# A change to a kernel

A Trainium2 kernel in raw Bass. Each change is traced through the code before it is run; then its result is given, and at the end why.

## The inputs

The reference program's inputs, by name, type and shape:

~~~text
x: float32 [3125, 128]
src: int32 [103125]
dst: int32 [103125]
edge_attr_32: float32 [103125, 32]
L0_gnn_Wq: float32 [256, 128]
L0_gnn_bq: float32 [256]
L0_gnn_Wk: float32 [256, 128]
L0_gnn_bk: float32 [256]
L0_gnn_Wv: float32 [256, 128]
L0_gnn_bv: float32 [256]
L0_gnn_We: float32 [256, 32]
L0_gnn_Wskip: float32 [128, 128]
L0_gnn_bskip: float32 [128]
L0_gnn_ln1_g: float32 [128]
L0_gnn_ln1_b: float32 [128]
L0_gnn_W1: float32 [256, 128]
L0_gnn_b1: float32 [256]
L0_gnn_W2: float32 [128, 256]
L0_gnn_b2: float32 [128]
L0_gnn_ln2_g: float32 [128]
L0_gnn_ln2_b: float32 [128]
L1_gnn_W0: float32 [128, 256]
L1_gnn_as0: float32 [4, 64]
L1_gnn_ad0: float32 [4, 64]
L1_gnn_b0: float32 [256]
L1_gnn_W1: float32 [256, 256]
L1_gnn_as1: float32 [4, 64]
L1_gnn_ad1: float32 [4, 64]
L1_gnn_b1: float32 [256]
L1_gnn_W2: float32 [256, 128]
L1_gnn_as2: float32 [4, 32]
L1_gnn_ad2: float32 [4, 32]
L1_gnn_b2: float32 [128]
L2_gnn_base_w_src: float32 [128, 128]
L2_gnn_spline_w_src: float32 [128, 128, 11]
L2_gnn_base_w_dst: float32 [128, 128]
L2_gnn_spline_w_dst: float32 [128, 128, 11]
L2_gnn_double_attn: float32 [1, 4, 32]
L2_gnn_bias: float32 [128]
L2_gnn_prelu_a: float32 []
L3_gnn_Wq: float32 [4, 128, 32]
L3_gnn_Wk: float32 [4, 128, 32]
L3_gnn_Wv: float32 [4, 128, 32]
~~~

## The kernel

This version passes the check below. Parts that the changes do not touch are left out, as marked.

~~~python
from contextlib import ExitStack
import numpy as np
import concourse.bass as bass
from concourse import mybir
F32 = mybir.dt.float32
I32 = mybir.dt.int32
BF16 = mybir.dt.bfloat16
ALU = mybir.AluOpType
ACT = mybir.ActivationFunctionType
X = mybir.AxisListType.X
P = 128
N = 3125
E = 103125
# ... lines 14 to 17 left out
G = 5
NG = NB // G
# ... lines 20 to 34 left out
QK = 4
# ... lines 36 to 39 left out
HALO = GE + 2
# ... lines 41 to 50 left out
    def sb(self, name, shape, dt=F32, stack=None):
        return (stack or self.keep).enter_context(self.nc.sbuf_tensor(name, shape, dt))
    def dram(self, name, shape, dt=F32):
        return self.nc.dram_tensor(name, shape, dt, kind="Internal").ap()
class Phase:
# ... lines 56 to 65 left out
    def sb(self, name, shape, dt=F32):
        return self.stack.enter_context(self.nc.sbuf_tensor(f"{self.name}_{name}", shape, dt))
    def ps(self, name, shape, dt=F32):
        return self.stack.enter_context(self.nc.psum_tensor(f"{self.name}_{name}", shape, dt))
    def close(self):
# ... lines 71 to 74 left out
        first = 0
        for i in range(1, len(numbers) + 1):
            if i == len(numbers) or numbers[i] != numbers[i - 1] + 1:
                self.nc.gpsimd.sem_clear(range(numbers[first], numbers[i - 1] + 1))
                first = i
# ... lines 80 to 83 left out
        self.eng, self.sem, self.steps, self.k, self.base, self.first = eng, sem, steps, 0, 0, steps is None
# ... lines 85 to 96 left out
    def link(self, ins):
        self.k += 1
        ins.then_inc(self.sem, 1)
        self.eng.wait_ge(self.sem, self.base + self.k)
# ... lines 101 to 105 left out
def reuse(eng, sem, i, per_step=1):
    if not (isinstance(i, int) and i == 0):
        eng.wait_ge(sem, i * per_step)
def behind(eng, sem, value):
    if not (isinstance(value, int) and value <= 0):
        eng.wait_ge(sem, value)
def bcast(ap, shape, axis):
    return ap.unsqueeze(axis).to_broadcast(shape)
def prepare(c, T, x_in, heads_in, dst_rows, pairs, W, table, spare):
# ... lines 115 to 126 left out
    before = ph.sb("before", [NB, 1])
# ... lines 128 to 134 left out
    S = ph.sb("S", [P, NB + 1])
# ... lines 136 to 150 left out
    gp = ph.sb("gp", [P, QK, HALO, 2], I32)
# ... lines 152 to 161 left out
    pt = ph.ps("pt", [P, 8, 512])
# ... lines 163 to 167 left out
    with nc.Block() as block:
        @block.gpsimd
        def _(g):
# ... lines 171 to 191 left out
        def _(sp):
# ... lines 193 to 201 left out
            rows = d_pen.rearrange("(k q u) e -> u q k e", k=QK, u=2)
            for u in range(2):
                sp.dma_start(rows[u], penf[:, :, u * P:u * P + P + 1]).then_inc(s("pen_out"), 16)
# ... lines 205 to 221 left out
        def _(pe):
# ... lines 223 to 225 left out
            pe.transpose(pt[:, 7, 0:NB], beginB[:], T.ident[0:NB, 0:NB]).then_inc(s("begin_ps"), 1)
            for i in range(3):
                node_in.tensor(pe, i)
            for n, (tag, of) in enumerate((("relf", relf), ("srcf", srcf), ("later", later))):
                pe.wait_ge(s(tag), 1)
                for u in range(2):
                    bank = 5 + (2 * n + u) % 3
# ... lines 233 to 245 left out
        def _(v):
# ... lines 247 to 300 left out
            v.nop(nofuse=True).then_inc(s("meta"), 1)
# ... lines 302 to 311 left out
            v.tensor_copy(srcf[:], gp[:, :, 1:GE + 1, 0]).then_inc(s("srcf"), 1)
# ... lines 313 to 353 left out
        def _(a):
# ... lines 355 to 378 left out
def message_pass(c, T, name, kind, H, C, W, F, table, nd, acc, attr=None, att=None, ring=None, own_to=None):
# ... lines 380 to 446 left out
    with nc.Block() as block:
        @block.gpsimd
        def _(gp):
            for ch in range(NCH):
                r = ch % RING
                gp.wait_ge(s("ix"), ch + 1)
                for g in range(SIZES[ch]):
                    if ch >= RING:
                        gp.wait_ge(s("scat"), BASE[ch - RING] + g + 1)
# ... lines 456 to 463 left out
        def _(sp):
            def landed(ch):
                for g in range(SIZES[ch]):
                    sp.wait_ge(s(f"got{ch % RING * GC + g}"), 32 * (ch // RING) + 32)
                sp.nop(nofuse=True).then_inc(s("chunk_in"), 1)
# ... lines 469 to 473 left out
            def attributes(ch, r, g):
                n = BASE[ch] + g
                first = sp.value_load(T.e0[0:1, bass.ds(n, 1)], min_val=0, max_val=E)
# ... lines 477 to 552 left out
        def _(v):
# ... lines 554 to 614 left out
            def messages(i, r, g):
# ... lines 616 to 619 left out
                rows = ring[:, r, 2 * g:2 * g + 2, :]
                if gatv2:
                    rows = rows.rearrange("p u (h c) -> p u h c", h=H)
# ... lines 623 to 628 left out
                v.tensor_tensor(val, val, bcast(w, [P, 2, H, C + 1], 3), ALU.mult).then_inc(s("msg"), 1)
# ... lines 630 to 637 left out
            def shrink_sums(ch):
# ... lines 639 to 645 left out
                else:
                    here = acc[:, bass.ds(block_of, 1), :].rearrange("p o (h c) -> p (o h) c", h=H)
                    v.tensor_tensor(here, here, bcast(shrink[:], [P, H, F // H], 2), ALU.mult).then_inc(s("shrunk"), 1)
                v.wait_ge(s("shrunk"), ch + 1)
            def node_maxima(ch, r, at):
# ... lines 651 to 706 left out
                if at == 7:
# ... lines 708 to 710 left out
                    if gat:
                        v.tensor_tensor(low_own[:], own[:], maxima, ALU.subtract).then_inc(s("low"), 1)
                    v.tensor_tensor(low[:], base, maxima, ALU.subtract).then_inc(s("low"), 1)
                    v.tensor_tensor(delta[:], by_head(runs[:, 0, 0:HT])[:, :, 0], by_head(maxima[0:1])[:, :, 0],
                                    ALU.subtract).then_inc(s("delta"), 1)
# ... lines 716 to 791 left out
        def _(pe):
# ... lines 793 to 829 left out
            def scatter(i, r, g):
# ... lines 831 to 841 left out
                for u in range(2):
                    rows = msgs[:, m % 2, u, :] if conv else ring[:, r, 2 * g + u, W - F:W]
                    last = pe.matmul(sc_ps[:, m % SCB, 0:F], which[:, u, :], rows, start=(u == 0), stop=(u == 1))
                last.then_inc(s("scat"), 1)
            def node_maxima(ch, r, at):
                if at == 0:
# ... lines 848 to 855 left out
                    pe.transpose(mx_ps[0:HT, V_T:V_T + P], lg[:, r if conv else 0, :], T.ident[:]).then_inc(s("v_T"), 1)
                if at == 2:
# ... lines 858 to 860 left out
                    pe.transpose(row_of(1), bwd[:, 0:1], T.ident[0:HT, 0:HT]).then_inc(s("rows_T"), 1)
# ... lines 862 to 867 left out
                if at == 6:
                    pe.wait_ge(s("whole"), ch + 1)
                    pe.nop(nofuse=True)
                    pe.transpose(mx_ps[:, WHOLE:WHOLE + HT], whole[:], T.ident[0:HT, 0:HT]).then_inc(s("whole_T"), 1)
# ... lines 872 to 876 left out
            def all_maximum(ch, at):
                if at == 0:
                    pe.wait_ge(s("by_v"), ch + 1)
                    pe.nop(nofuse=True)
                    pe.transpose(mx_ps[0:1, 0:P], top1[:], T.ident[:]).then_inc(s("v_T"), 1)
# ... lines 882 to 906 left out
        def _(a):
# ... lines 908 to 934 left out
            def widened(n):
# ... lines 936 to 939 left out
                a.copy(ohT[:, n % 2], turned[:, n // RG % RB, n % RG]).then_inc(s("ohT"), 1)
            def indices(ch, r):
                a.copy(ixb[:, r, 0:2 * SIZES[ch]], T.src[:, bass.ds(2 * BASE[ch], 2 * SIZES[ch])]).then_inc(s("ix"), 1)
            def tile_passes(ch):
                a.copy(pen[:], T.pen[0:HT, bass.ds(ch, 1), :].rearrange("p o e -> p (o e)")).then_inc(s("passes"), 1)
# ... lines 945 to 947 left out
            def weights(ch, r):
# ... lines 949 to 958 left out
                if gatv2:
                    a.activation(ring[:, r, 0:ct, :].rearrange("p t (h c) -> p t h c", h=H)[:, :, :, C],
                                 lg[:, 0, 0:H * ct].rearrange("p (t h) -> p t h", h=H), ACT.Exp,
                                 bias=T.level[:, ch, 0:1]).then_inc(s("p"), 1)
# ... lines 963 to 996 left out
class Dense:
    def __init__(self, c, T, name, acc=None, ph=None, pt=None):
        self.c, self.T, self.nc = c, T, c.nc
        self.ph = ph or Phase(c, name)
        self.s, self.sb = self.ph.sem, self.ph.sb
        self.pt = self.ph.ps("pt", [P, 8, 512]) if pt is None else pt
        self.small = self.sb("small", [P, 3, G])
        self.cen = self.sb("cen", [P, G, P])
        self.stats = self.sb("stats", [P, G, 6])
        self.mv = self.sb("mv", [P, G, 2])
# ... lines 1007 to 1011 left out
    def norm_vector(self, v, ch, i, src, out, tag, relu=False, gain=None, shift=None):
        s, small, cen, stats, mv = self.s, self.small, self.cen, self.stats, self.mv
# ... lines 1014 to 1016 left out
        v.nop(nofuse=True)
# ... lines 1018 to 1020 left out
        v.tensor_scalar(small[:, 1, :], mv[:, :, 1], LN_EPS, None, ALU.add).then_inc(s(f"{tag}_var"), 1)
# ... lines 1022 to 1028 left out
        for j in range(G):
            rstd = small[:, 2, j:j + 1]
            if gain is None:
                last = v.tensor_scalar(out[:, j, :], cen[:, j, :], rstd, 0.0, ALU.mult, ALU.max)
            else:
                last = v.scalar_tensor_tensor(out[:, j, :], cen[:, j, :], rstd, shift[:], ALU.mult, ALU.add)
# ... lines 1035 to 1040 left out
class NodeIn:
    def __init__(self, c, T, ph, pt, W, table, spare):
        self.d = Dense(c, T, "in", ph=ph, pt=pt)
        self.T, self.W, self.s, self.pt, self.table = T, W, ph.sem, pt, table
        sb = ph.sb
# ... lines 1046 to 1051 left out
    def weights(self, sp):
        for t, w in ((self.wq, "L0_Wq"), (self.bq, "L0_bq"), (self.kx, "L0_kx")):
            sp.dma_start(t[:], self.W[w]).then_inc(self.s("weights_in"), 16)
    def td_part(self, i, j):
        return self.T.nd322[:, i * G:(i + 1) * G, j * 322:(j + 1) * 322]
    def widen_vector(self, v):
        v.wait_ge(self.s("weights_in"), 48)
        v.tensor_copy(self.bq_wide, bcast(self.bq[:], [P, 2, P], 2)).then_inc(self.s("bq_wide"), 1)
    def fold_tensor(self, pe):
        s, pt = self.s, self.pt
        pe.wait_ge(s("weights_in"), 48)
# ... lines 1063 to 1069 left out
        s, pt = self.s, self.pt
# ... lines 1071 to 1073 left out
    def norm(self, v, ch, i):
        s, d = self.s, self.d
        if i > 1:
            v.wait_ge(s(f"h_out{i % 2}"), 16 * (i // 2))
            v.wait_ge(s("hT_ps"), i - 1)
        d.norm_vector(v, ch, i, d.group(self.T.xs, i), self.h[:, i % 2], "ln").then_inc(s("h"), 1)
    def td_vector(self, v, i):
# ... lines 1081 to 1084 left out
        v.tensor_tensor(self.rest[:, i % 2], self.pt[:, 0:G, 0:322], bcast(self.b[:], [P, G, 322], 1), ALU.add
                        ).then_inc(s("td"), 1)
    def gpsimd(self, gp, i):
        s = self.s
        rest = self.rest[:, i % 2]
        gp.wait_ge(s("td_first"), i + 1)
        gp.tensor_tensor(rest, rest, self.td_part(i, 0), ALU.subtract).then_inc(s("td_rest"), 1)
        gp.wait_ge(s("td_second"), i + 1)
        gp.tensor_tensor(self.td_part(i, 2), rest, self.td_part(i, 1), ALU.subtract).then_inc(s("td_third"), 1)
    def tensor(self, pe, i):
        s, pt = self.s, self.pt
# ... lines 1096 to 1100 left out
        for j in range(G):
            last = pe.transpose(pt[:, j, 0:P], self.h[:, i % 2, j, :], self.T.ident[:])
        last.then_inc(s("hT_ps"), 1)
        pe.wait_ge(s("hT"), i + 1)
        for j in range(G):
            last = pe.matmul(pt[:, j, 0:322], self.T.hs[:, i * G + j, :], self.m[:], start=True, stop=True)
# ... lines 1107 to 1112 left out
    def turned_scalar(self, a, i):
        s, pt = self.s, self.pt
        a.wait_ge(s("hT_ps"), i + 1)
        a.copy(self.T.hs[:, i * G:(i + 1) * G, :], pt[:, 0:G, 0:P]).then_inc(s("hT"), 1)
    def first_scalar(self, a, i):
        s = self.s
        a.wait_ge(s("td"), i + 1)
        a.copy(self.td_part(i, 0), self.rest[:, i % 2]).then_inc(s("td_first"), 1)
    def second_scalar(self, a, i):
        s = self.s
        a.wait_ge(s("td_rest"), i + 1)
        a.copy(self.td_part(i, 1), self.rest[:, i % 2]).then_inc(s("td_second"), 1)
def project_weights(v, s, w, HC, a_src, a_dst, prod, heads=4):
    parts = w.shape[1]
    for side, vec in enumerate((a_src, a_dst)):
        v.tensor_tensor(prod[:, side], w[:, :, 0:HC], bcast(vec[:], [P, parts, HC], 1), ALU.mult
                        ).then_inc(s("w_prod"), 1)
    v.wait_ge(s("w_prod"), 2)
    for side in range(2):
        v.tensor_reduce(w[:, :, HC + side * heads:HC + (side + 1) * heads],
                        prod[:, side].rearrange("p m (h c) -> p m h c", h=heads), X, ALU.add).then_inc(s("w_full"), 1)
def in_three(eng, sem, parts, x, rest, base=0):
    eng.tensor_copy(parts(0), x).then_inc(sem, 1)
    eng.wait_ge(sem, base + 1)
    eng.tensor_tensor(rest, x, parts(0), ALU.subtract).then_inc(sem, 1)
# ... lines 1138 to 1140 left out
    eng.tensor_tensor(rest, rest, parts(1), ALU.subtract).then_inc(sem, 1)
    eng.wait_ge(sem, base + 4)
    eng.tensor_copy(parts(2), rest).then_inc(sem, 1)
def own_logits(v, s, T, ab, own8):
    v.tensor_tensor(own8[:, :, 4:8], ab[:, :, 0:4], ab[:, :, 4:8], ALU.add).then_inc(s("own_sum"), 1)
    v.tensor_copy(own8[:, :, 0:4], ab[:, :, 4:8])
    v.wait_ge(s("own_sum"), 1)
    v.scalar_tensor_tensor(own8[:, :, 4:8], own8[:, :, 4:8], NEG_SLOPE, own8[:, :, 4:8], ALU.mult, ALU.max
                           ).then_inc(s("own_sum"), 1)
    v.wait_ge(s("own_sum"), 2)
    split = T.nd24[:].rearrange("p b (k j) -> p b k j", j=3)
    in_three(v, s("own_parts"), lambda j: split[:, :, :, j], own8[:], ab[:])
def node_after_conv(c, T, W, acc, table):
    H, C, HC = 2, 160, 256
    ph = Phase(c, "conv_out")
    s, sb = ph.sem, ph.sb
    pt = ph.ps("pt", [P, 8, 512])
    acc = acc.rearrange("p b (h c) -> p b h c", h=H)
    names = {"wv": ("L0_WvT", [P, 2 * P]), "web": ("L0_web", [67, P]), "wskip": ("L0_WskipT", [P, P]),
             "w1": ("L0_W1T", [P, 2 * P]), "b1": ("L0_b1", [P, 2]), "w2": ("L0_W2T", [P, 2, P])}
    w = {k: sb(k, shape) for k, (_, shape) in names.items()}
    w0 = sb("w0_full", [P, 1, HC + 8])
    vec_of = {"g1": "L0_ln1_g", "s1": "L0_ln1_b", "g2": "L0_ln2_g", "s2": "L0_ln2_b", "b2": "L0_b2",
              "a_src": "L1_as0", "a_dst": "L1_ad0"}
    vecs = {k: sb(k, [P, W[n].shape[-1]]) for k, n in vec_of.items()}
    passing = sb("passing", [P, P])
    den, rden = sb("den", [P, G, H]), sb("rden", [P, G, H])
    agg, att = sb("agg", [P, G, 2, P]), sb("att", [P, G, 67])
    aggT, attT = sb("aggT", [P, G, 2, P]), sb("attT", [67, G, P])
# ... lines 1170 to 1185 stand in the diff
            gp.memset(T.xs[:, NB - 1, :], 0.0).then_inc(s("x_pad"), 1)
            gp.wait_ge(s("weights_in"), 16 * n_loads)
            gp.wait_ge(s("x_in"), 32)
            for i in range(NG):
                reuse(gp, s("x1"), i)
# ... lines 1191 to 1203 stand in the diff
            sp.wait_ge(s("x_pad"), 1)
            sp.dma_start(T.xs[0:N - (NB - 1) * P, NB - 1, :], W["x"][(NB - 1) * P:N, :]).then_inc(s("x_in"), 16)
            for i in range(NG):
                sp.wait_ge(s("rows"), i + 1)
                sp.dma_start(rows_of(table, i), rows[:].rearrange("p g h c -> p g (h c)")).then_inc(s("rows_out"), 16)
            sp.wait_ge(s("rows_out"), 16 * NG)
        @block.vector
        def _(v):
            ch = Chain(v, s("dve"))
            ch.begin(0)
            def attention(i):
                mine = acc[:, blocks(i)]
                reuse(v, s("aggT_ps"), i)
                ch.link(v.tensor_scalar(den[:], mine[:, :, :, C], 1e-16, 2.0, ALU.add, ALU.mult))
                ch.link(v.reciprocal(rden[:], den[:]))
                v.tensor_tensor(agg[:], mine[:, :, :, 0:P], bcast(rden[:], [P, G, H, P], 3), ALU.mult)
                v.tensor_tensor(att[:, :, 0:66].rearrange("p g (h c) -> p g h c", h=H), mine[:, :, :, P:],
# ... lines 1221 to 1227 stand in the diff
                ch.link(last)
# ... lines 1229 to 1240 stand in the diff
                    last = v.scalar_tensor_tensor(h1[:, j, :], cen[:, j, :], std[:, 0, j:j + 1], vecs["s1"][:],
                                                  ALU.mult, ALU.add)
                last.then_inc(s("h1"), 1)
            def bend(i):
                v.wait_ge(s("up"), i + 1)
                flat = lambda t: t[:].rearrange("p m g n -> p (m g n)")
                v.scalar_tensor_tensor(flat(f1), flat(up), 0.01, flat(up), ALU.mult, ALU.max).then_inc(s("f1"), 1)
            def last_norms(i):
# ... lines 1249 to 1265 stand in the diff
                                       ).then_inc(s("shift3"), 1)
            v.memset(rows[:, :, :, 64], 1.0)
# ... lines 1268 to 1283 stand in the diff
        @block.tensor
# ... lines 1285 to 1355 stand in the diff
                a.wait_ge(s(f"var{n}"), i + 1)
                a.activation(std[:, n, :], var[:, n, :], ACT.Sqrt).then_inc(s(f"std{n}"), 1)
# ... lines 1358 to 1365 stand in the diff
                    last = a.activation(h[:, j, :], T.xs[:, i * G + j, :], ACT.Relu, bias=shift3[:, j:j + 1],
                                        scale=std[:, 2, j:j + 1])
                last.then_inc(s("h"), 1)
# ... lines 1369 to 1404 stand in the diff
    mine = own[:, i * G:(i + 1) * G, :].rearrange("p g (h c) -> p g h c", h=H)
    ch.link(v.tensor_tensor(loop_part[:], mine[:, :, :, 0:C + 1], grp[:, :, :, C + 1:C + 2].to_broadcast([P, G, H, C + 1]),
                            ALU.mult))
    ch.link(v.tensor_tensor(total[:], loop_part[:], grp[:, :, :, 0:C + 1], ALU.add))
    ch.link(v.tensor_scalar(rden[:], total[:, :, :, C], 1e-30, None, ALU.max))
    ch.link(v.reciprocal(rden[:], rden[:]))
def node_between_gats(c, T, W, name, bias_n, w_n, as_n, ad_n, HC, acc, ring, table):
    H, C = 4, 64
    CO = HC // H
    ph = Phase(c, name)
    s, sb = ph.sem, ph.sb
    pt = ph.ps("pt", [P, 8, 512])
    acc = acc.rearrange("p b (h c) -> p b h c", h=H)
    w = sb("w", [P, 2, HC + 8])
    bias = sb("bias", [P, 2])
    vec_of = {"a_src": as_n, "a_dst": ad_n}
    vecs = {k: sb(k, [P, W[n].shape[-1]]) for k, n in vec_of.items()}
    rden = sb("rden", [P, G, H])
    own = ring[:, OWN_AT:OWN_AT + NB, :]
    front, back = [ring[:, k, :].rearrange("p t w -> p (t w)") for k in (slice(0, OWN_AT), slice(OWN_AT + NB, RING * CT))]
    n_total, n_o, n_hT, n_rows = 2 * G * H * (C + 1), 2 * G * H * C, 4 * G * P, 2 * G * H * (CO + 2)
    total = front[:, 0:n_total].rearrange("p (b g h c) -> p b g h c", b=2, g=G, h=H)
    o = front[:, n_total:n_total + n_o].rearrange("p (b g f) -> p b g f", b=2, g=G)
    hT = back[:, 0:n_hT].rearrange("p (b m g n) -> p b m g n", b=2, m=2, g=G)
    rows = back[:, n_hT:n_hT + n_rows].rearrange("p (b g h c) -> p b g h c", b=2, g=G, h=H)
    ab, own8 = sb("ab", [P, NB, 8]), sb("own8", [P, NB, 8])
    prod = sb("prod", [P, 2, 2, HC])
    blocks = lambda i: slice(i * G, (i + 1) * G)
    with c.nc.Block() as block:
        @block.sync
        def _(sp):
            sp.dma_start(w[:, :, 0:HC], W[w_n]).then_inc(s("weights_in"), 16)
            for k, t in vecs.items():
                sp.dma_start(t[:], W[vec_of[k]].partition_broadcast(P)).then_inc(s("weights_in"), 16)
            sp.dma_start(bias[:], W[bias_n]).then_inc(s("bias_in"), 16)
            for i in range(NG):
                sp.wait_ge(s("rows"), i + 1)
                sp.dma_start(rows_of(table, i), rows[:, i % 2].rearrange("p g h c -> p g (h c)")
# ... lines 1443 to 1446 left out
        def _(gp):
            for i in range(NG):
                mine = own[:, blocks(i), :].rearrange("p g (h c) -> p g h c", h=H)
                behind(gp, s("o"), i - 1)
                gp.tensor_tensor(total[:, i % 2], mine[:, :, :, 0:C + 1],
                                 acc[:, blocks(i), :, C + 1:C + 2].to_broadcast([P, G, H, C + 1]), ALU.mult
                                 ).then_inc(s("loops"), 1)
        @block.vector
        def _(v):
            ch = Chain(v, s("dve"))
            ch.begin(0)
            def divided(i):
                here = total[:, i % 2]
                v.wait_ge(s("loops"), i + 1)
                ch.link(v.tensor_tensor(here, here, acc[:, blocks(i), :, 0:C + 1], ALU.add))
                ch.link(v.tensor_scalar(rden[:], here[:, :, :, C], 1e-30, None, ALU.max))
                ch.link(v.reciprocal(rden[:], rden[:]))
                behind(v, s("hT_ps"), i - 1)
                v.tensor_tensor(o[:, i % 2].rearrange("p g (h c) -> p g h c", h=H), here[:, :, :, 0:C],
                                bcast(rden[:], [P, G, H, C], 3), ALU.mult).then_inc(s("o"), 1)
            for m in range(2):
                last = v.memset(rows[:, m, :, :, CO], 1.0)
            last.then_inc(s("one"), 1)
            divided(0)
            v.wait_ge(s("weights_in"), 48)
            project_weights(v, s, w, HC, vecs["a_src"], vecs["a_dst"], prod)
            for i in range(1, NG):
                divided(i)
            v.wait_ge(s("ab"), NG)
            own_logits(v, s, T, ab, own8)
        @block.tensor
        def _(pe):
            def turn(i):
                pe.wait_ge(s("o"), i + 1)
                reuse(pe, s("hT"), i)
                for j in range(G):
                    for m in range(2):
                        to = pt[:, 5 + m, j * P:(j + 1) * P] if j < 4 else pt[:, 7, m * P:(m + 1) * P]
                        last = pe.transpose(to, o[:, i % 2, j, m * P:(m + 1) * P], T.ident[:])
                last.then_inc(s("hT_ps"), 1)
            def project(i):
                pe.wait_ge(s("hT"), i + 1)
                reuse(pe, s("rows"), i)
                for j in range(G):
                    for m in range(2):
                        last = pe.matmul(pt[:, j, 0:HC + 8], hT[:, i % 2, m, j, :], w[:, m, :], start=(m == 0), stop=(m == 1))
                last.then_inc(s("xp_ps"), 1)
            turn(0)
            pe.wait_ge(s("w_full"), 2)
# ... lines 1496 to 1500 left out
        def _(a):
            def take_turned(i):
                a.wait_ge(s("hT_ps"), i + 1)
                behind(a, s("xp_ps"), i - 1)
                for m in range(2):
                    a.activation(hT[:, i % 2, m, 0:4, :], pt[:, 5 + m, :].rearrange("p (g n) -> p g n", g=4), ACT.Relu,
                                 bias=bias[:, m:m + 1])
                    last = a.activation(hT[:, i % 2, m, 4, :], pt[:, 7, m * P:(m + 1) * P], ACT.Relu, bias=bias[:, m:m + 1])
                last.then_inc(s("hT"), 1)
            def take_rows(i):
                a.wait_ge(s("xp_ps"), i + 1)
                reuse(a, s(f"rows_out{i % 2}"), i // 2, 16)
                a.copy(ab[:, blocks(i), :], pt[:, 0:G, HC:HC + 8]).then_inc(s("ab"), 1)
                a.copy(rows[:, i % 2, :, :, CO + 1], pt[:, 0:G, HC:HC + 4])
                a.copy(rows[:, i % 2, :, :, 0:CO], pt[:, 0:G, 0:HC].rearrange("p g (h c) -> p g h c", h=H)
                       ).then_inc(s("rows"), 1)
# ... lines 1517 to 1525 left out
def linear_in_weights(v, s, w, w_att, att_of, level, att, slope):
    v.tensor_scalar(att[:], att_of[:], 1.0 - slope, None, ALU.mult)
    v.tensor_scalar(level[:], att_of[:], slope, None, ALU.mult).then_inc(s("level"), 1)
    v.wait_ge(s("level"), 1)
    for f in range(1 + BASES):
        if f:
            v.wait_ge(s("w_full"), f)
        v.tensor_tensor(w_att[:], w[:, f, :, :, 0:32], bcast(level[:].rearrange("p (h c) -> p h c", h=4), [P, 2, 4, 32], 1),
                        ALU.mult).then_inc(s("w_att"), 1)
        v.wait_ge(s("w_att"), f + 1)
        v.tensor_reduce(w[:, f, :, :, 32], w_att[:], X, ALU.add).then_inc(s("w_full"), 1)
def node_kan(c, T, W, acc, own, table, att):
    H, C = 4, 32
    HC = H * (C + 1)
    ph = Phase(c, "kan")
    s, sb = ph.sem, ph.sb
    pt = ph.ps("pt", [P, 8, 512])
# ... lines 1543 to 1546 left out
    b2 = sb("b2", [P, P])
# ... lines 1548 to 1553 left out
    stats, mv = sb("stats", [P, G, 6]), sb("mv", [P, G, 2])
    var, std, shift = sb("var", [P, G]), sb("std", [P, G]), sb("shift", [P, G])
    hT, ex = sb("hT", [P, G * P]), sb("ex", [P, G * P])
# ... lines 1557 to 1561 left out
    rows = sb("rows", [P, G, HC])
    blocks = lambda i: slice(i * G, (i + 1) * G)
    with c.nc.Block() as block:
        @block.sync
        def _(sp):
            sp.dma_start(w[:], W["L2_w"]).then_inc(s("weights_in"), 16)
            sp.dma_start(b2[:], W["L1_b2"].partition_broadcast(P)).then_inc(s("weights_in"), 16)
            sp.dma_start(att_of[:], W["L2_att"].partition_broadcast(P)).then_inc(s("weights_in"), 16)
            for i in range(NG):
                sp.wait_ge(s("both"), i + 1)
                sp.dma_start(rows_of(table, i), rows[:]).then_inc(s("both_out"), 16)
            sp.wait_ge(s("both_out"), 16 * NG)
        @block.gpsimd
        def _(gp):
            def self_loops(i):
# ... lines 1577 to 1581 left out
                gp.tensor_tensor(xb[:], T.xs[:, blocks(i), :], bcast(b2[:], [P, G, P], 1), ALU.add).then_inc(s("xb"), 1)
            gp.wait_ge(s("weights_in"), 48)
            self_loops(0)
            for n in range(NG * G):
# ... lines 1586 to 1588 left out
                gp.wait_ge(s("square1"), n + 1)
                gp.tensor_tensor(cube1[:, n % 2], cube1[:, n % 2], near1[:, n % 2], ALU.mult).then_inc(s("cube1"), 1)
        @block.vector
        def _(v):
            ch = Chain(v, s("dve"))
            ch.begin(0)
            def x_after(i):
# ... lines 1596 to 1611 left out
                v.tensor_scalar(var[:], mv[:, :, 1], LN_EPS, None, ALU.add).then_inc(s("var"), 1)
            def scales(i):
                v.wait_ge(s("std"), i + 1)
                ch.link(v.reciprocal(std[:], std[:]))
                v.scalar_tensor_tensor(shift[:], mv[:, :, 0], -1.0, std[:], ALU.mult, ALU.mult).then_inc(s("shift"), 1)
# ... lines 1617 to 1629 left out
            def splines(n):
# ... lines 1631 to 1633 left out
                v.tensor_tensor(feat[:, n % 3], cube2[:, n % 3], cube1[:, n % 2], ALU.subtract).then_inc(s("splines"), 1)
# ... lines 1635 to 1638 left out
            v.wait_ge(s("weights_in"), 48)
# ... lines 1640 to 1658 left out
        def _(pe):
            def turn(i):
# ... lines 1661 to 1664 left out
                last.then_inc(s("hT_ps"), 1)
# ... lines 1666 to 1677 left out
            pe.wait_ge(s("w_full"), 1 + BASES)
# ... lines 1679 to 1683 left out
        def _(a):
# ... lines 1685 to 1692 left out
            def deviation(i):
                a.wait_ge(s("var"), i + 1)
                a.activation(std[:], var[:], ACT.Sqrt).then_inc(s("std"), 1)
            def features(i):
                a.wait_ge(s("hT_ps"), i + 1)
                reuse(a, s("silu"), i)
                a.copy(hT[:, 0:512], pt[:, 5, :])
                a.copy(hT[:, 512:], pt[:, 6, 0:P]).then_inc(s("hT"), 1)
                a.wait_ge(s("hT"), i + 1)
                a.activation(ex[:], hT[:], ACT.Exp, scale=-1.0).then_inc(s("ex"), 1)
# ... lines 1703 to 1705 left out
            def squares(n):
# ... lines 1707 to 1709 left out
                a.nop(nofuse=True).then_inc(s("near2"), 1)
# ... lines 1711 to 1713 left out
            def results(i):
# ... lines 1715 to 1717 left out
                a.copy(rows[:], pt[:, 0:G, 0:HC]).then_inc(s("both"), 1)
# ... lines 1719 to 1734 left out
def node_after_kan(c, T, W, acc, table):
    H, C = 4, 32
    d = Dense(c, T, "kan_out", acc)
    s, pt = d.s, d.pt
    w = d.sb("w", [P, 3 * P])
    bias = d.sb("bias", [P, P])
# ... lines 1741 to 1755 left out
    hT = d.sb("hT", [P, G, P])
    rows = d.sb("rows", [P, 2, G, P + H * (C + 1)])
    val = rows[:, :, :, P:].rearrange("p b g (h c) -> p b g h c", h=H)
    with c.nc.Block() as block:
        @block.sync
        def _(sp):
            sp.dma_start(w[:], W["L3_w"]).then_inc(s("weights_in"), 16)
            sp.dma_start(bias[:], W["L2_bias"].partition_broadcast(P)).then_inc(s("weights_in"), 16)
            sp.dma_start(slope[:], W["L2_prelu_a"].partition_broadcast(P)).then_inc(s("weights_in"), 16)
            for i in range(NG):
                sp.wait_ge(s("qvk"), i + 1)
                sp.dma_start(rows_of(table, i), rows[:, i % 2]).then_inc(s(f"qvk_out{i % 2}"), 16)
# ... lines 1768 to 1770 left out
        def _(v):
# ... lines 1772 to 1786 left out
            v.wait_ge(s("weights_in"), 48)
# ... lines 1788 to 1801 left out
        def _(pe):
            pe.wait_ge(s("weights_in"), 48)
            for i in range(NG):
# ... lines 1805 to 1808 left out
                last.then_inc(s("hT_ps"), 1)
                pe.wait_ge(s("hT"), i + 1)
# ... lines 1811 to 1814 left out
        def _(a):
# ... lines 1816 to 1819 left out
            for i in range(NG):
                a.wait_ge(s("hT_ps"), i + 1)
                a.copy(hT[:], pt[:, 0:G, 3 * P:4 * P]).then_inc(s("hT"), 1)
# ... lines 1823 to 1828 left out
                a.copy(rows[:, i % 2, :, 0:P], pt[:, 0:G, 0:P]).then_inc(s("qvk"), 1)
    d.ph.close()
def node_out(c, T, acc, out):
    H, C = 4, 32
# ... lines 1833 to 1839 left out
    with c.nc.Block() as block:
        @block.vector
        def _(v):
# ... lines 1843 to 1850 left out
        def _(sp):
# ... lines 1852 to 1859 left out
def build(nc, A, out):
    c = Ctx(nc)
    T = Tables()
    T.ident = c.sb("ident", [P, P])
    T.ones = c.sb("ones", [1, P])
    T.iota = c.sb("iota", [P, P])
    T.turn = c.sb("turn", [4 * ROW, 4 * ROW])
    T.pid = c.sb("pid", [P, 1])
    T.one = c.sb("one", [P, 1])
    T.xs = c.sb("xs", [P, NB, P])
    T.hs = c.sb("hs", [P, NB, P])
    T.src = c.sb("src", [P, 2 * QN], I32)
    T.rel = c.sb("rel", [P, 2 * QN])
    T.flag = c.sb("flag", [P, 2 * QN])
    T.blk = c.sb("blk", [1, QN], I32)
    T.e0 = c.sb("e0", [1, QN], I32)
    T.chosen = c.sb("chosen", [P, NCH])
    T.first = c.sb("first", [P, NCH])
    T.level = c.sb("level", [P, NCH, 2])
    T.pen = c.sb("pen", [4 * ROW, NCH + 1, P + 1])
    T.pent = c.sb("pent", [1, NCH + 1, 2, ROW])
    T.nd24 = c.sb("nd24", [P, NB, 24], BF16)
    T.d_rel = c.dram("d_rel", [QN, GE], BF16)
    T.d_turned = c.dram("d_turned", [-(-NGR // RG), P, RG * GE], BF16)
    T.d_plain = c.dram("d_plain", [-(-NGR // RG), P, RG * GE])
# ... lines 1885 to 1888 left out
    T.nd322 = c.sb("nd322", [P, NB, 3 * 322], BF16, stack=nodes)
# ... lines 1890 to 1895 left out
    att = c.sb("att", [P, P])
    sums_of = lambda f: acc[:, 0:NB * f].rearrange("p (b f) -> p b f", f=f)
    for n, after in (("gat0", ("mid0", "L1_b0", "L1_W1", "L1_as1", "L1_ad1", 256)),
                     ("gat1", ("mid1", "L1_b1", "L1_W2", "L1_as2", "L1_ad2", 128))):
# ... lines 1900 to 1905 left out
    T.nd = c.sb("nd", [P, NB, 132])
# ... lines 1907 to 1912 left out
def arrange(inputs):
    a = {k: np.ascontiguousarray(v) for k, v in inputs.items()}
    src, dst = a["src"], a["dst"]
# ... lines 1916 to 1965 left out
~~~

## The check

Each version is built for the chip and then run in the instruction-level simulator with its race detector on. The run must end, and the outputs must be finite and agree with the reference within bounds. A version can fail by a data race, a semaphore race, a deadlock, NaN or inf, wrong values, a read of memory that it has not written, or a refusal by the build. The simulator fills memory that was never written with NaN and refuses most reads of bytes that still belong to an earlier tile.

## Change 1, to the kernel above

~~~diff
--- before.py
+++ after.py
@@ -1170,16 +1170,24 @@
     stats, mv, cen = sb("stats", [P, G, 6]), sb("mv", [P, G, 2]), sb("cen", [P, G, P])
     var, std = sb("var", [P, 3, G]), sb("std", [P, 3, G])
     shift3 = sb("shift3", [P, G])
-    h1, h1b, h1T = sb("h1", [P, G, P]), sb("h1b", [P, G, P]), sb("h1T", [P, G, P])
+    h1, h1b, h1T = sb("h1", [P, G, P]), sb("h1b", [P, 2, G, P]), sb("h1T", [P, G, P])
     up, f1 = sb("up", [P, 2, G, P]), sb("f1", [P, 2, G, P])
     pre, xs2 = sb("pre", [P, G, P]), sb("xs2", [P, G, P])
     h, hT = sb("h", [P, G, P]), sb("hT", [P, G, P])
     rows = sb("rows", [P, G, 4, 66])
     ab, own8 = sb("ab", [P, NB, 8]), sb("own8", [P, NB, 8])
     prod = sb("prod", [P, 2, 1, HC])
-    n_loads = len(w) + 1 + len(vecs)
+    first = ("wv", "web", "wskip")
+    n_loads = len(w) - len(first) + 1 + len(vecs)
     blocks = lambda i: slice(i * G, (i + 1) * G)
-    mixed = pt[:, 0:G, 0:P]
+    TURNED, HIGH, DOWN, LEFT = 0, 4, 7, 6
+    tile_of = lambda bank, n: pt[:, bank + n // 4, n % 4 * P:(n % 4 + 1) * P]
+    mixed = lambda j: tile_of(TURNED, j)
+    f2 = lambda j: tile_of(DOWN, j) if j < 4 else pt[:, TURNED + 3, HC:HC + P]
+    h1T_of = lambda j: tile_of(HIGH, j)
+    hT_of = lambda j: tile_of(TURNED + 2, j)
+    xp_of = lambda j: pt[:, (TURNED + 2, TURNED + 2, LEFT, LEFT, TURNED + 3)[j], j % 2 * HC:(j % 2 + 1) * HC]
+    ab_of = lambda j: pt[:, TURNED + 3, HC + P + 8 * j:HC + P + 8 * (j + 1)]
     with c.nc.Block() as block:
         @block.gpsimd
         def _(gp):
@@ -1191,13 +1199,14 @@
                 gp.tensor_tensor(xs2[:], T.xs[:, blocks(i), :], bcast(vecs["s2"][:], [P, G, P], 1), ALU.add
                                  ).then_inc(s("xs2"), 1)
                 gp.wait_ge(s("h1"), i + 1)
-                gp.tensor_tensor(h1b[:], h1[:], bcast(vecs["b2"][:], [P, G, P], 1), ALU.add).then_inc(s("h1b"), 1)
+                behind(gp, s("pre"), i - 1)
+                gp.tensor_tensor(h1b[:, i % 2], h1[:], bcast(vecs["b2"][:], [P, G, P], 1), ALU.add).then_inc(s("h1b"), 1)
         @block.sync
         def _(sp):
-            for k, (n, _) in names.items():
-                sp.dma_start(w[k][:], W[n]).then_inc(s("weights_in"), 16)
-            for k, t in vecs.items():
-                sp.dma_start(t[:], W[vec_of[k]].partition_broadcast(P)).then_inc(s("weights_in"), 16)
+            for k in first:
+                sp.dma_start(w[k][:], W[names[k][0]]).then_inc(s("first_in"), 16)
+            for k in ("w1", "b1", "w2"):
+                sp.dma_start(w[k][:], W[names[k][0]]).then_inc(s("weights_in"), 16)
             sp.dma_start(w0[:, 0, 0:HC], W["L1_W0"]).then_inc(s("weights_in"), 16)
             sp.dma_start(T.xs[:, 0:NB - 1, :], W["x"][0:(NB - 1) * P, :].rearrange("(b p) f -> p b f", p=P)
                          ).then_inc(s("x_in"), 16)
@@ -1221,7 +1230,7 @@
                                 bcast(rden[:], [P, G, H, 33], 3), ALU.mult).then_inc(s("agg"), 1)
             def moments(src, n):
                 for j in range(G):
-                    last = v.bn_stats(out=stats[:, j, :], in_=src[:, j, :])
+                    last = v.bn_stats(out=stats[:, j, :], in_=src(j))
                 ch.link(last)
                 for j in range(G):
                     last = v.bn_aggr(out=mv[:, j, :], in_=stats[:, j, :])
@@ -1229,12 +1238,13 @@
                 v.tensor_scalar(var[:, n, :], mv[:, :, 1], LN_EPS, None, ALU.add).then_inc(s(f"var{n}"), 1)
             def scaled(src, n, i, gain):
                 for j in range(G):
-                    v.scalar_tensor_tensor(cen[:, j, :], src[:, j, :], mv[:, j, 0:1], gain[:], ALU.subtract, ALU.mult)
+                    v.scalar_tensor_tensor(cen[:, j, :], src(j), mv[:, j, 0:1], gain[:], ALU.subtract, ALU.mult)
                 v.wait_ge(s(f"std{n}"), i + 1)
                 ch.link(v.reciprocal(std[:, n, :], std[:, n, :]))
             def first_norm(i):
                 v.wait_ge(s("mixed"), i + 1)
                 reuse(v, s("h1b"), i)
+                behind(v, s("h1T_ps"), i)
                 moments(mixed, 0)
                 scaled(mixed, 0, i, vecs["g1"])
                 for j in range(G):
@@ -1249,17 +1259,21 @@
                 x = T.xs[:, blocks(i), :]
                 v.wait_ge(s("f2_ps"), i + 1)
                 v.wait_ge(s("h1b"), i + 1)
-                v.tensor_tensor(pre[:, 0:4, :], h1b[:, 0:4, :], pt[:, 5, :].rearrange("p (g n) -> p g n", g=4), ALU.add)
-                ch.link(v.tensor_tensor(pre[:, 4, :], h1b[:, 4, :], pt[:, 6, 0:P], ALU.add))
-                moments(pre, 1)
-                scaled(pre, 1, i, vecs["g2"])
+                reuse(v, s("rows"), i)
+                v.tensor_tensor(pre[:, 0:4, :], h1b[:, i % 2, 0:4, :], pt[:, DOWN, :].rearrange("p (g n) -> p g n", g=4),
+                                ALU.add)
+                ch.link(v.tensor_tensor(pre[:, 4, :], h1b[:, i % 2, 4, :], f2(4), ALU.add))
+                ch_pre = lambda j: pre[:, j, :]
+                v.nop(nofuse=True).then_inc(s("pre"), 1)
+                moments(ch_pre, 1)
+                scaled(ch_pre, 1, i, vecs["g2"])
                 v.wait_ge(s("xs2"), i + 1)
                 for j in range(G):
                     last = v.scalar_tensor_tensor(x[:, j, :], cen[:, j, :], std[:, 1, j:j + 1], xs2[:, j, :],
                                                   ALU.mult, ALU.add)
                 ch.link(last)
                 v.nop(nofuse=True).then_inc(s("x1"), 1)
-                moments(x, 2)
+                moments(lambda j: x[:, j, :], 2)
                 v.wait_ge(s("std2"), i + 1)
                 ch.link(v.reciprocal(std[:, 2, :], std[:, 2, :]))
                 v.scalar_tensor_tensor(shift3[:], mv[:, :, 0], -1.0, std[:, 2, :], ALU.mult, ALU.mult
@@ -1268,16 +1282,18 @@
             v.memset(att[:, :, 66], 1.0).then_inc(s("one"), 1)
             v.wait_ge(s("one"), 1)
             attention(0)
+            v.wait_ge(s("first_in"), 16 * len(first))
+            v.tensor_tensor(passing[:], w["wskip"][:], T.ident[:], ALU.add).then_inc(s("passing"), 1)
             v.wait_ge(s("weights_in"), 16 * n_loads)
-            v.tensor_tensor(passing[:], w["wskip"][:], T.ident[:], ALU.add).then_inc(s("passing"), 1)
             project_weights(v, s, w0, HC, vecs["a_src"], vecs["a_dst"], prod)
             for k in range(NG + 1):
-                if k:
-                    last_norms(k - 1)
                 if k < NG:
                     first_norm(k)
                     if k + 1 < NG:
                         attention(k + 1)
+                if k:
+                    last_norms(k - 1)
+                if k < NG:
                     bend(k)
             v.wait_ge(s("ab"), NG)
             own_logits(v, s, T, ab, own8)
@@ -1285,71 +1301,80 @@
         def _(pe):
             def turn_sums(i):
                 pe.wait_ge(s("agg"), i + 1)
-                reuse(pe, s("up"), i)
-                behind(pe, s("rows"), i - 1)
+                reuse(pe, s("h1"), i)
+                behind(pe, s("pre"), i - 1)
                 for j in range(G):
                     for m in range(2):
-                        pe.transpose(pt[:, j, m * P:(m + 1) * P], agg[:, j, m, :], T.ident[:])
-                    last = pe.transpose(pt[0:67, j, 2 * P:3 * P], att[:, j, :], T.ident[:])
+                        pe.transpose(tile_of(TURNED, 2 * j + m), agg[:, j, m, :], T.ident[:])
+                    last = pe.transpose(tile_of(TURNED, 2 * G + j)[0:67, :], att[:, j, :], T.ident[:])
                 last.then_inc(s("aggT_ps"), 1)
             def mix(i):
                 pe.wait_ge(s("aggT"), i + 1)
                 for j in range(G):
                     for m in range(2):
-                        pe.matmul(pt[:, j, 0:P], aggT[:, j, m, :], w["wv"][:, m * P:(m + 1) * P], start=(m == 0), stop=False)
-                    pe.matmul(pt[:, j, 0:P], attT[:, j, :], w["web"][:], start=False, stop=False)
-                    last = pe.matmul(pt[:, j, 0:P], T.hs[:, i * G + j, :], passing[:], start=False, stop=True)
+                        pe.matmul(mixed(j), aggT[:, j, m, :], w["wv"][:, m * P:(m + 1) * P], start=(m == 0), stop=False)
+                    pe.matmul(mixed(j), attT[:, j, :], w["web"][:], start=False, stop=False)
+                    last = pe.matmul(mixed(j), T.hs[:, i * G + j, :], passing[:], start=False, stop=True)
                 last.then_inc(s("mixed"), 1)
             def turn_h1(i):
                 pe.wait_ge(s("h1"), i + 1)
+                reuse(pe, s("up"), i)
                 for j in range(G):
-                    last = pe.transpose(pt[:, j // 4, j % 4 * P:(j % 4 + 1) * P], h1[:, j, :], T.ident[:])
+                    last = pe.transpose(h1T_of(j), h1[:, j, :], T.ident[:])
                 last.then_inc(s("h1T_ps"), 1)
             def way_up(i):
                 pe.wait_ge(s("h1T"), i + 1)
+                behind(pe, s("rows"), i - 1)
                 flat = h1T[:].rearrange("p g n -> p (g n)")
                 for m in range(2):
-                    pe.matmul(pt[:, m, :], w["w1"][:, m * P:(m + 1) * P], flat[:, 0:512], start=True, stop=True)
-                    last = pe.matmul(pt[:, 2, m * P:(m + 1) * P], w["w1"][:, m * P:(m + 1) * P], flat[:, 512:], start=True,
-                                     stop=True)
+                    pe.matmul(pt[:, HIGH + m, :], w["w1"][:, m * P:(m + 1) * P], flat[:, 0:512], start=True, stop=True)
+                    last = pe.matmul(pt[:, LEFT, m * P:(m + 1) * P], w["w1"][:, m * P:(m + 1) * P], flat[:, 512:],
+                                     start=True, stop=True)
                 last.then_inc(s("up_ps"), 1)
             def way_down(i):
                 pe.wait_ge(s("f1"), i + 1)
-                behind(pe, s("rows"), i)
+                reuse(pe, s("pre"), i)
                 for j in range(G):
+                    if j == 4:
+                        reuse(pe, s("hT"), i)
                     for m in range(2):
-                        last = pe.matmul(pt[:, 5 + j // 4, j % 4 * P:(j % 4 + 1) * P], f1[:, m, j, :], w["w2"][:, m, :],
-                                         start=(m == 0), stop=(m == 1))
+                        last = pe.matmul(f2(j), f1[:, m, j, :], w["w2"][:, m, :], start=(m == 0), stop=(m == 1))
                 last.then_inc(s("f2_ps"), 1)
             def turn_h(i):
                 pe.wait_ge(s("h"), i + 1)
-                for j in range(4):
-                    pe.transpose(pt[:, 7, j * P:(j + 1) * P], h[:, j, :], T.ident[:])
-                pe.transpose(pt[:, 6, P:2 * P], h[:, 4, :], T.ident[:]).then_inc(s("hT_ps"), 1)
+                if i + 1 < NG:
+                    pe.wait_ge(s("aggT"), i + 2)
+                for j in range(G):
+                    last = pe.transpose(hT_of(j), h[:, j, :], T.ident[:])
+                last.then_inc(s("hT_ps"), 1)
             def project(i):
                 pe.wait_ge(s("hT"), i + 1)
+                pe.wait_ge(s("up"), min(i + 2, NG))
                 for j in range(G):
-                    last = pe.matmul(pt[:, 3 + j, 0:HC + 8], hT[:, j, :], w0[:, 0, :], start=True, stop=True)
+                    pe.matmul(xp_of(j), hT[:, j, :], w0[:, 0, 0:HC], start=True, stop=True)
+                    last = pe.matmul(ab_of(j), hT[:, j, :], w0[:, 0, HC:], start=True, stop=True)
                 last.then_inc(s("xp_ps"), 1)
-            pe.wait_ge(s("weights_in"), 16 * n_loads)
+            turn_sums(0)
+            pe.wait_ge(s("first_in"), 16 * len(first))
+            pe.wait_ge(s("passing"), 1)
+            mix(0)
             for k in range(NG + 1):
                 if k < NG:
-                    turn_sums(k)
-                if k == 0:
-                    pe.wait_ge(s("passing"), 1)
-                    pe.wait_ge(s("w_full"), 2)
-                if k:
-                    way_down(k - 1)
-                if k < NG:
-                    mix(k)
+                    turn_h1(k)
+                    if k + 1 < NG:
+                        turn_sums(k + 1)
+                    if k == 0:
+                        pe.wait_ge(s("weights_in"), 16 * n_loads)
+                        pe.wait_ge(s("w_full"), 2)
+                    way_up(k)
+                    if k + 1 < NG:
+                        mix(k + 1)
                 if k:
                     turn_h(k - 1)
                 if k < NG:
-                    turn_h1(k)
+                    way_down(k)
                 if k:
                     project(k - 1)
-                if k < NG:
-                    way_up(k)
         @block.scalar
         def _(a):
             def deviation(i, n):
@@ -1358,8 +1383,9 @@
             def take_sums(i):
                 a.wait_ge(s("aggT_ps"), i + 1)
                 reuse(a, s("mixed"), i)
-                a.copy(aggT[:], pt[:, 0:G, 0:2 * P].rearrange("p g (m n) -> p g m n", m=2))
-                a.copy(attT[:], pt[0:67, 0:G, 2 * P:3 * P]).then_inc(s("aggT"), 1)
+                flat = pt[:, TURNED:TURNED + 4, :].rearrange("p b n -> p (b n)")
+                a.copy(aggT[:].rearrange("p g m n -> p (g m n)"), flat[:, 0:2 * G * P])
+                a.copy(attT[:].rearrange("p g n -> p (g n)"), flat[0:67, 2 * G * P:3 * G * P]).then_inc(s("aggT"), 1)
             def next_h(i):
                 a.wait_ge(s("shift3"), i + 1)
                 for j in range(G):
@@ -1369,36 +1395,53 @@
             def take_up(i):
                 a.wait_ge(s("up_ps"), i + 1)
                 for m in range(2):
-                    a.activation(up[:, m, 0:4, :], pt[:, m, :].rearrange("p (g n) -> p g n", g=4), ACT.Identity,
+                    a.activation(up[:, m, 0:4, :], pt[:, HIGH + m, :].rearrange("p (g n) -> p g n", g=4), ACT.Identity,
                                  bias=w["b1"][:, m:m + 1])
-                    last = a.activation(up[:, m, 4, :], pt[:, 2, m * P:(m + 1) * P], ACT.Identity, bias=w["b1"][:, m:m + 1])
+                    last = a.activation(up[:, m, 4, :], pt[:, LEFT, m * P:(m + 1) * P], ACT.Identity,
+                                        bias=w["b1"][:, m:m + 1])
                 last.then_inc(s("up"), 1)
+            def take_h1(i):
+                a.wait_ge(s("h1T_ps"), i + 1)
+                a.copy(h1T[:, 0:4, :], pt[:, HIGH, :].rearrange("p (g n) -> p g n", g=4))
+                a.copy(h1T[:, 4, :], h1T_of(4)).then_inc(s("h1T"), 1)
+            def take_h(i):
+                a.wait_ge(s("hT_ps"), i + 1)
+                a.copy(hT[:, 0:4, :], pt[:, TURNED + 2, :].rearrange("p (g n) -> p g n", g=4))
+                a.copy(hT[:, 4, :], hT_of(4)).then_inc(s("hT"), 1)
             def take_rows(i):
                 a.wait_ge(s("xp_ps"), i + 1)
                 reuse(a, s("rows_out"), i, 16)
-                a.copy(ab[:, blocks(i), :], pt[:, 3:8, HC:HC + 8]).then_inc(s("ab"), 1)
-                a.copy(rows[:, :, :, 65], pt[:, 3:8, HC:HC + 4])
-                a.copy(rows[:, :, :, 0:64], pt[:, 3:8, 0:HC].rearrange("p g (h c) -> p g h c", h=4)).then_inc(s("rows"), 1)
+                wide = pt[:, TURNED + 3, HC + P:HC + P + 8 * G].rearrange("p (g e) -> p g e", e=8)
+                a.copy(ab[:, blocks(i), :], wide).then_inc(s("ab"), 1)
+                a.copy(rows[:, :, :, 65], wide[:, :, 0:4])
+                for half, bank in enumerate((TURNED + 2, LEFT)):
+                    a.copy(rows[:, 2 * half:2 * half + 2, :, 0:64],
+                           pt[:, bank, :].rearrange("p (g h c) -> p g h c", g=2, h=4))
+                a.copy(rows[:, 4, :, 0:64], xp_of(4).rearrange("p (h c) -> p h c", h=4)).then_inc(s("rows"), 1)
+            for k, t in vecs.items():
+                a.dma_start(t[:], W[vec_of[k]].partition_broadcast(P)).then_inc(s("weights_in"), 16)
             a.wait_ge(s("one"), 1)
+            take_sums(0)
+            deviation(0, 0)
             for k in range(NG + 1):
                 if k < NG:
-                    take_sums(k)
+                    take_h1(k)
                 if k:
                     deviation(k - 1, 1)
+                if k + 1 < NG:
+                    take_sums(k + 1)
+                if k < NG:
+                    if k == 0:
+                        a.wait_ge(s("weights_in"), 16 * n_loads)
+                    take_up(k)
+                if k:
                     deviation(k - 1, 2)
                     next_h(k - 1)
-                    a.wait_ge(s("hT_ps"), k)
-                    a.copy(hT[:, 0:4, :], pt[:, 7, :].rearrange("p (g n) -> p g n", g=4))
-                    a.copy(hT[:, 4, :], pt[:, 6, P:2 * P]).then_inc(s("hT"), 1)
-                if k < NG:
-                    deviation(k, 0)
-                    a.wait_ge(s("h1T_ps"), k + 1)
-                    a.copy(h1T[:, 0:4, :], pt[:, 0, :].rearrange("p (g n) -> p g n", g=4))
-                    a.copy(h1T[:, 4, :], pt[:, 1, 0:P]).then_inc(s("h1T"), 1)
+                    take_h(k - 1)
+                if k + 1 < NG:
+                    deviation(k + 1, 0)
                 if k:
                     take_rows(k - 1)
-                if k < NG:
-                    take_up(k)
     ph.close()
 def with_self_loop(v, ch, i, acc, own, loop_part, total, rden, H, C):
     grp = acc[:, i * G:(i + 1) * G]
~~~

### Trace

1. The diff in order.
- `h1b` gets two slots. The first weights get their own semaphore `first_in`, and PSUM is laid out again through `tile_of`, `mixed`, `f2`, `h1T_of`, `hT_of`, `xp_of` and `ab_of`.
- GpSimd gains `behind(gp, s("pre"), i - 1)`. SP loads three weights on `first_in`, and the vectors move to the ACT queue.
- Vector: `moments` and `scaled` take a function, `first_norm` waits for `h1T_ps`, and `last_norms` waits for `rows` and raises `pre`. The passing sum moves up, and `last_norms(k-1)` now follows `attention(k+1)`.
- PE: new targets, new waits and a new order. ACT: flat copies, `take_h1`, `take_h`, three-part rows and a new order.

2. Layout, with `NB` = 25 blocks, so `NG` = 5, and with `HC` = 256. Turned sums are tiles 0..14, filling banks 0-2 and bank 3 columns 0:384. `mixed` is bank 0 plus bank 1 columns 0:128. `h1T` is bank 4 plus bank 5 columns 0:128. `up` is banks 4, 5 and 6 (0:256). `f2` is bank 7 plus bank 3 (256:384). `hT` is bank 2 plus bank 3 (0:128). `xp` is bank 2, bank 6 and bank 3 (0:256), and `ab` is bank 3 (384:424). No matmul output crosses a bank. Each accumulation group finishes before the next `start=True` in its bank, and clearing bits leaves data alone, as the Trainium skill's PSUM page says.

3. Load counts. `n_loads` = 6 - 3 + 1 + 7 = 11. `weights_in` gets 3 + 1 from SP and 7 from ACT, so 176 is reached only when all have landed, and every wait on it asks for that total. `first_in` reaches 48. `mix(0)` reads `wv` and `web` after 48 and `passing` after its own semaphore. ACT reads `b1` in `take_up(0)` after the full wait. Vector reads `g1` after its full wait. PE reads `w1` and `w0` after `weights_in` and `w_full` 2. Each has its writer.

4. Shapes. `flat[:, 0:2 * G * P]` is 1280 columns, matching aggT's 5x2x128 in tile order 2j+m. Columns 1280:1920 are tiles 10..14, on 67 partitions. `wide` is 5x8. The two halves of `rows` take j = 0,1 from bank 2 and j = 2,3 from bank 6, and j = 4 comes from bank 3. These match `xp_of`.

5. Does `turn_sums(k+1)` overwrite anything live in banks 0-3? `reuse(pe, s("h1"), i)` asks for h1 >= k+1, so `mixed(k)` has been read. `pre` >= k means `last_norms(k-1)` has read `f2(4)`. That norm began with `reuse(v, s("rows"), i)`, rows >= k-1, so `take_rows(k-2)` has left banks 2 and 3. For k = 0 only h1 >= 1 applies, and nothing else exists yet. Closed.

6. `turn_h(k-1)` writes banks 2 and 3 and waits aggT >= k+1, yet the newest turned sums are k+1 and need aggT k+2. Is the wait one short? PE passes `mix(k+1)` first, and that waits for aggT k+2. At k = 4 there is no further turn, and its value of 5 is enough. Old `xp` is covered by h >= k, since `last_norms(k-1)` required rows >= k-1. At k = 5 this reads rows >= 4.

7. Bank 3 carries `f2(4)`, `hT`, `xp` and `ab`. `way_down(k)` waits hT >= k before j == 4, so `take_h(k-1)` is done reading. `project(k-1)` then writes bank 3 beside an unread `f2(4)` of k. Can Vector read it meanwhile? `last_norms(k)` needs rows >= k, raised by `take_rows(k-1)` after `xp_ps`. Both the PE write and the ACT read of that bank are therefore over. Columns are disjoint, so the data survives.

8. Banks 4-7. `turn_h1(k)` waits up >= k. `way_up(k)` waits h1T k+1 and rows >= k-1, freeing bank 6 from `take_rows(k-2)`. `project(k-1)` waits up >= k+1, so `take_up(k)` has left bank 6. `project(4)` asks for min(6, 5) = 5. Bank 7 is rewritten by `way_down(k)` after pre >= k. No pair is left unordered.

9. SBUF reuse. `h1` is rewritten by `first_norm(k)` after h1b >= k and h1T_ps >= k. `h1b` slot i%2 is rewritten after pre >= i-1, which covers the reader two trips back. `up` of k follows PE's f1 >= k wait in `way_down(k-1)`, so `bend(k-1)` is complete. `f1` of k follows `last_norms(k-1)`'s wait f2_ps k. `h1T` and `hT` are rewritten after ACT itself waited for `up_ps` and `xp_ps` of the previous trip. `h` is rewritten after hT_ps. `agg` waits for aggT_ps. `shift3` of k waits std2 k+1, which ACT raises after `next_h(k-1)`. The `pre` semaphore is raised by a nop, which the PSUM page warns is no completion signal. Here `ch.link` has just waited for the final reader, and the earlier add precedes it on Vector's strict FIFO with the link waited.

10. Deadlock, trip k = 1. Vector runs `first_norm(1)` (mixed 2 from PE's trip 0, std0 2 from ACT's end of trip 0), `attention(2)` (aggT_ps 2) and `last_norms(0)` up to `pre` 1. PE has done `turn_h1(1)` and now `turn_sums(2)`. ACT does `take_h1(1)`, `deviation(0,1)`, `take_sums(2)` and `take_up(1)`, with `way_up(1)` asking rows >= 0, so no wait. `deviation(0,2)` frees Vector's std2, and `next_h(0)`, `turn_h(0)` and `take_h(0)` follow. Vector's `bend(1)` has up 2, so `way_down(1)` and `project(0)` run. ACT's `deviation(2,0)` needs `first_norm(2)`: mixed 3 is issued, h1b >= 2 comes from GpSimd trip 1 after x1 >= 1, and h1T_ps is 2. None of these needs `rows`. Then `take_rows(0)` runs.

11. Last trips. At k = 4 `take_sums` and `deviation(k+1,0)` drop out on all sides. `last_norms(4)` needs rows 4 from `take_rows(3)`, fed by `project(3)`. At k = 5 `turn_h(4)` and `project(4)` finish, and ab reaches 5. Trip 0: PE's w_full wait follows `turn_sums(1)`, whose agg 2 needs only `mix(0)`; `project_weights` runs earlier on Vector. No cycle.

12. Space grows by one `h1b` slot of 2560 bytes per partition, and the total cannot be formed from the printed lines. DMA from ACT is HWDGE and legal for these plain loads. The lines of `Phase.sem` are left out.

13. Weighing: the riskiest new access is `project(k-1)` writing bank 3 while `f2(4)` of k waits there to be read. `reuse(v, s("rows"), i)` in `last_norms` closes it. Every other sharing found a wait, and the order of the four queues advances through first, middle and last trips. The residual risk is the unseen lines and two queues feeding `weights_in`. The forecast is a pass.

Verdict before the run: it passes the check (chance of passing: 84 in 100).

### Result

The version passed the check. It also gave the right result on a Trainium2 chip.

## Why change 1 passed

A near version failed with a data race:

~~~text
PsumBankConflict: PSUM bank conflict (core 0): PE WRITE(conv_out_pt) and the earlier DVE READ(conv_out_pt) both use PSUM bank 6, partitions 0-31, and nothing orders them: the earlier instruction is DVE instruction #3723 and engine PE is only synchronized with DVE instructions through #3721.
Prior Instruction I-54194 : DVE TensorTensor out=[dt.float32@conv_out_pre_set+512:[[640, 128], [1, 128]]] in=[dt.float32@conv_out_h1b_set+512:[[1280, 128], [1, 128]], dt.float32@conv_out_pt_set+3328:[[4096, 128], [1, 128]]] op=AluOpType.add  update:S[conv_out_dve]++1
[cut]
~~~

From that version to this one (the hunks that bear on the fault; 4 others are left out):

~~~diff
--- before.py
+++ after.py
@@ -1184,9 +1184,9 @@
     tile_of = lambda bank, n: pt[:, bank + n // 4, n % 4 * P:(n % 4 + 1) * P]
     mixed = lambda j: tile_of(TURNED, j)
-    f2 = lambda j: tile_of(DOWN, j) if j < 4 else pt[:, LEFT, 2 * P:3 * P]
+    f2 = lambda j: tile_of(DOWN, j) if j < 4 else pt[:, TURNED + 3, HC:HC + P]
     h1T_of = lambda j: tile_of(HIGH, j)
     hT_of = lambda j: tile_of(TURNED + 2, j)
-    xp_of = lambda j: pt[:, TURNED + 2 + j // 2, j % 2 * HC:(j % 2 + 1) * HC] if j < 4 else pt[:, TURNED + 1, P:P + HC]
-    ab_of = lambda j: pt[:, TURNED + 1, P + HC + 8 * j:P + HC + 8 * (j + 1)]
+    xp_of = lambda j: pt[:, (TURNED + 2, TURNED + 2, LEFT, LEFT, TURNED + 3)[j], j % 2 * HC:(j % 2 + 1) * HC]
+    ab_of = lambda j: pt[:, TURNED + 3, HC + P + 8 * j:HC + P + 8 * (j + 1)]
     with c.nc.Block() as block:
         @block.gpsimd
@@ -1260,4 +1260,5 @@
                 v.wait_ge(s("f2_ps"), i + 1)
                 v.wait_ge(s("h1b"), i + 1)
+                reuse(v, s("rows"), i)
                 v.tensor_tensor(pre[:, 0:4, :], h1b[:, i % 2, 0:4, :], pt[:, DOWN, :].rearrange("p (g n) -> p g n", g=4),
                                 ALU.add)
@@ -1324,4 +1325,5 @@
             def way_up(i):
                 pe.wait_ge(s("h1T"), i + 1)
+                behind(pe, s("rows"), i - 1)
                 flat = h1T[:].rearrange("p g n -> p (g n)")
                 for m in range(2):
@@ -1346,4 +1350,5 @@
             def project(i):
                 pe.wait_ge(s("hT"), i + 1)
+                pe.wait_ge(s("up"), min(i + 2, NG))
                 for j in range(G):
                     pe.matmul(xp_of(j), hT[:, j, :], w0[:, 0, 0:HC], start=True, stop=True)
~~~

The riskiest sharing is a PSUM bank that PE writes while Vector still has `f2(4)` to read. In the near version, `f2(4)` was `pt[:, LEFT, 2 * P:3 * P]`. The message's read at pt+3328 is 6·512+256, which is that tile, and h1b+512 is block 4 of slot 0.

The PE write is not named. It is likely `way_up(k)` into `LEFT`: `xp_of` did not use bank 6 there, and `way_down(k)` waits for `pre`. PE then knew Vector only up to about `agg`, raised by `attention(k + 1)` just before `last_norms(k - 1)`.

The deciding rule comes from the PSUM page and the message: two engines on one bank and quadrant need an order, even on disjoint columns.

The new `f2` puts block 4 in bank 3, so Vector never reads bank 6. In its place ACT reads `xp` there, ordered by `behind(pe, s("rows"), i - 1)` in `way_up` and by `pe.wait_ge(s("up"), min(i + 2, NG))` in `project`.

In bank 3, `project(k-1)` writes and `take_rows(k-1)` reads while `f2(4)` of k stands. `reuse(v, s("rows"), i)` holds Vector until both are over. The near version also lacks that line, but its layout differs; no run of the new layout without the line is printed (not run).

The trace in hindsight. The forecast was right. Step 7 decided it, with step 8 for bank 6.

Step 11 is false where it says "whose agg 2 needs only `mix(0)`". `attention(1)` follows `project_weights` and `first_norm(0)` on Vector, so agg 2 also needs `weights_in` at 176, `std0` at 1 and `aggT_ps` at 1. None of these waits on PE's `w_full` wait, so no cycle arises.

The other counts hold on recount: 11 loads, 176, columns 384:424, and 2560 bytes for the slot. Steps 12 and 13 leave the space total and the `Phase` lines open. The pass settles both, and also the two queues that feed `weights_in`, for the simulator; the chip gave the right result too.

To carry over. When PSUM tiles are repacked so that several stages share a bank, list every engine that touches each bank and find the wait ordering each cross-engine pair, even where the columns are disjoint.
